# A change to a kernel

A Trainium2 kernel in raw Bass. Each change is traced through the code before it is run; then its result is given, and at the end why.

## The inputs

The reference program's inputs, by name, type and shape:

~~~text
x: float32 [16, 112, 256]
ctx_1024: float32 [16, 375, 256]
mask_1x1xSxS2_if1: int32 [1, 1, 112, 375]
mask_BxS2_bf1: bool [16, 375]
L0_attn_Wqkv: float32 [256, 768]
L0_attn_bqkv: float32 [768]
L0_attn_Wproj: float32 [256, 256]
L0_attn_bproj: float32 [256]
L0_attn_gamma: float32 []
L0_xattn_W_q: float32 [256, 256]
L0_xattn_W_k: float32 [256, 256]
L0_xattn_W_v: float32 [256, 256]
L0_xattn_W_o: float32 [256, 256]
L0_ffn_gate_w: float32 [256, 8]
L0_ffn_gate_b: float32 [8]
L0_ffn_w1: float32 [8, 256, 1024]
L0_ffn_b1: float32 [8, 1024]
L0_ffn_w2: float32 [8, 1024, 256]
L0_ffn_b2: float32 [8, 256]
L0_ffn_ws1: float32 [256, 1024]
L0_ffn_bs1: float32 [1024]
L0_ffn_ws2: float32 [1024, 256]
L0_ffn_bs2: float32 [256]
L1_attn_Wq: float32 [256, 256]
L1_attn_bq: float32 [256]
L1_attn_Wk: float32 [256, 256]
L1_attn_bk: float32 [256]
L1_attn_Wv: float32 [256, 256]
L1_attn_bv: float32 [256]
L1_attn_Wo: float32 [256, 256]
L1_attn_bo: float32 [256]
L1_attn_J_attn: float32 [16, 16, 16]
L1_attn_lambda_attn: float32 []
L1_xattn_W_q: float32 [256, 256]
L1_xattn_b_q: float32 [256]
L1_xattn_W_kv: float32 [256, 512]
L1_xattn_b_kv: float32 [512]
L1_xattn_W_o: float32 [256, 256]
L1_xattn_b_o: float32 [256]
L1_ffn_q_w: float32 [1024, 256]
L1_ffn_k_w: float32 [1024, 256]
L1_ffn_v_w: float32 [64, 256, 128]
L1_ffn_o_w: float32 [64, 128, 256]
L1_ffn_sel_v_w: float32 [64, 256]
L1_ffn_sel_o_w: float32 [64, 256]
L1_ffn_route_scale: float32 [1]
~~~

## The kernel

This version passes the check below. Parts that the changes do not touch are left out, as marked.

~~~python
from contextlib import ExitStack
import concourse.bass as bass
from concourse import mybir
F32 = mybir.dt.float32
F32R = mybir.dt.float32r
U8 = mybir.dt.uint8
I32 = mybir.dt.int32
BF16 = mybir.dt.bfloat16
ALU = mybir.AluOpType
ACT = mybir.ActivationFunctionType
AX = mybir.AxisListType
B, T, D = 16, 112, 256
TOK = B * T
P = 128
DC = D // P
S2 = 375
KT, KP = 3, 125
CB = 4
NC = B // CB
CT = CB * T
ST = 2 * P
H, HD = 16, 16
EPS = 1e-5
NEG = 4.0e9
ds = bass.ds
# ... lines 26 to 42 left out
    def sem(self, name):
        self.sems.append(self.nc.alloc_semaphore(f"{self.name}_{name}"))
        return self.sems[-1]
    def block(self):
        return self.stack.enter_context(self.nc.Block())
class Chain:
    def __init__(self, engine, sem, base=0):
        self.engine, self.sem, self.base, self.n = engine, sem, base, 0
    def link(self, instruction, passed=None):
        self.n += 1
        instruction.then_inc(self.sem, 1)
        if passed is None:
            self.engine.wait_ge(self.sem, self.base + self.n)
        else:
            wait_apart(self.engine, passed, (self.sem, self.base + self.n))
def wait(engine, sem, count):
    if not isinstance(count, int) or count > 0:
        engine.wait_ge(sem, count)
def wait_apart(engine, passed, *waits):
    for sem, count in waits:
        wait(engine, sem, count)
    if not all(isinstance(count, int) for sem, count in waits):
        engine.sem_inc(passed, 1)
def split_product(nc, out, w, x, first=True, last=True):
    nc.tensor.matmul(out, w[0], x[0], start=first, stop=False)
    nc.tensor.matmul(out, w[0], x[1], start=False, stop=False)
    return nc.tensor.matmul(out, w[1], x[0], start=False, stop=last)
def rows(ap, n):
    return ap.rearrange("(a n) -> a n", a=1).broadcast_to([n, ap.shape[0]])
def column(ap, m):
    return ap[m * P:(m + 1) * P].rearrange("(p a) -> p a", a=1)
def stage_load(nc, x_in, x, xt, ident, pairs, gate):
    with Stage(nc, "load") as s:
        ps = s.banks("ps", 4)
        loaded = [s.sem(f"loaded{c}") for c in range(NC)]
        pairs_loaded, ident_zero, ident_ready = s.sem("pairs_loaded"), s.sem("ident_zero"), s.sem("ident_ready")
        transposed, xt_ready = s.sem("transposed"), s.sem("xt_ready")
# ... lines 80 to 97 left out
        def _(pe):
            pe.wait_ge(ident_ready, 1)
            for c in range(NC):
                pe.wait_ge(loaded[c], 16)
                for d in range(DC):
                    n = c * DC + d
                    if n >= 4:
                        pe.wait_ge(xt_ready, n - 3)
# ... lines 106 to 110 left out
        def _(act):
            for n in range(NC * DC):
                c, d = n // DC, n % DC
                act.wait_ge(transposed, n + 1)
                nc.scalar.copy(xt[:, d, c * CT:(c + 1) * CT], ps[:, n % 4, 0:CT]).then_inc(xt_ready, 1)
def stage_decay_attention(nc, x, xt, ident, w, wp, qk_bias, v_bias, y_bias, gam, ahead):
    with Stage(nc, "decay") as s:
        power = s.sb("power", [T, T])
        mask = s.sb("mask", [T, T])
        half = s.sb("half", [T, CB])
        xs = s.sb("xs", [P, DC, CT])
        qk = s.sb("qk", [P, 4, CT])
        v = s.sb("v", [T, CB, D])
        sc = s.sb("sc", [T, CB, T])
        mx = s.sb("mx", [T, CB])
        e = s.sb("e", [T, CB, T])
        rs = s.sb("rs", [T, CB])
        ri = s.sb("ri", [T, CB])
        pr = s.sb("pr", [T, CB, T])
        pt = s.sb("pt", [T, CB, T])
        o = s.sb("o", [P, DC, CT])
        y = s.sb("y", [T, CB, D])
        st = s.sb("st", [T, CB, 6])
        mv = s.sb("mv", [T, CB, 2])
        var = s.sb("var", [T, CB])
        rstd = s.sb("rstd", [T, CB])
        xn = s.sb("xn", [T, CB, D])
        ps = s.banks("ps", 8)
        act_passed, dve_passed = s.sem("act_passed"), s.sem("dve_passed")
        mask_ready, pool_chain = s.sem("mask_ready"), s.sem("pool_chain")
        half_ready = s.sem("half_ready")
        xs_ready, qk_done, v_done, qk_ready = (s.sem(n) for n in ("xs_ready", "qk_done", "v_done", "qk_ready"))
        chain = s.sem("chain")
# ... lines 144 to 157 stand in the diff
                sp.dma_start(tile, source).then_inc(sem, 16)
        @block.gpsimd
        def _(pool):
            c = Chain(pool, pool_chain)
            pool.memset(half[:], -0.5).then_inc(half_ready, 1)
            c.link(pool.iota(power[:], pattern=[[-1, T]], base=0, channel_multiplier=1,
                             allow_small_or_imprecise_dtypes=True))
            c.link(pool.tensor_scalar_max(power[:], power[:], 0.0))
            c.link(pool.tensor_tensor(mask[:], gam[:].broadcast_to([T, T]), power[:], ALU.pow))
            pool.affine_select(out=mask[:], in_=mask[:], compare_op=ALU.is_ge, fill=0.0, base=0,
                               pattern=[[-1, T]], channel_multiplier=1).then_inc(mask_ready, 1)
            with pool.Fori(0, NC) as c:
                pool.wait_ge(var_ready, c + 1)
                pool.tensor_tensor(rstd[:], var[:], half[:], ALU.pow).then_inc(rstd_ready, 1)
                pool.wait_ge(xn_ready, c + 1)
# ... lines 173 to 186 stand in the diff
                    for k in range(DC):
                        last = nc.tensor.matmul(ps[0:T, 4 + j // 2, (j % 2) * D:(j % 2 + 1) * D],
                                                xs[:, k, j * T:(j + 1) * T], w[:, k, 2 * D:3 * D],
                                                start=k == 0, stop=k == DC - 1)
                last.then_inc(v_done, 1)
            def turn_out(c):
# ... lines 193 to 199 stand in the diff
                pe.wait_ge(qk_ready, 4 * c + 4)
                for j in range(CB):
                    for k in range(DC):
# ... lines 203 to 218 stand in the diff
                        last = nc.tensor.matmul(ps[:, d, j * T:(j + 1) * T], v[:, j, d * P:(d + 1) * P],
# ... lines 220 to 232 stand in the diff
        def _(act):
            def queries_keys(c):
                for m in range(4):
                    act.wait_ge(qk_done, 4 * c + m + 1)
                    if m == 0:
                        wait(act, s_done, c)
                    nc.scalar.activation(qk[:, m, :], ps[:, m, 0:CT], ACT.Identity,
                                         bias=qk_bias[:, m:m + 1]).then_inc(qk_ready, 1)
# ... lines 241 to 259 stand in the diff
            nc.scalar.copy(xs[:], xt[:, :, 0:CT]).then_inc(xs_ready, 1)
            queries_keys(0)
            over_chunks(act, step)
            store_turned(NC - 1)
        @block.vector
        def _(dve):
            def values(c, ch):
# ... lines 267 to 293 stand in the diff
                for j in range(CB):
# ... lines 295 to 309 stand in the diff
            over_chunks(dve, step)
def stage_cross_attention(nc, name, x, xt, ident, ctx, wraw, w_loaded, cx_raw, ctx_loaded, transposed, constants,
                          const_loaded, mask, mask_by_batch, ahead):
    with Stage(nc, name) as s:
        QW, KW, VW, OW = range(4)
        wt = [s.sb(f"w{n}", [P, DC, D]) for n in range(4)]
        w = [wt[n] if transposed[n] else wraw[:, n] for n in range(4)]
        biases = constants is not None
        qk_bias, v_bias, o_bias = constants or (s.sb("qk_bias", [P, 2, DC]), s.sb("v_bias", [P, D]), s.sb("o_bias", [T, D]))
        half = s.sb("half", [T, 1])
        cx = s.sb("cx", [P, DC, S2])
        PAIR = 2 * HD
        KEYS = S2 + S2 % 2
        ks = s.sb("ks", [P, 2 * DC, S2], F32R)
        qs = s.sb("qs", [P, 2 * DC, T], F32R)
        k_dram = [s.dram(f"k_dram{b}", [2 * D, S2]) for b in range(2)]
        q_dram = [s.dram(f"q_dram{b}", [2 * D, T]) for b in range(2)]
        kk = [s.sb(f"k{b}", [3 * PAIR, H // 2, KEYS], F32R) for b in range(2)]
        q = [s.sb(f"q{b}", [3 * PAIR, H // 2, 2, T], F32R) for b in range(2)]
# ... lines 329 to 331 left out
        NB = 8
        sc = s.sb("sc", [T, NB, S2])
        mn = [s.sb(f"mn{b}", [T, H]) for b in range(2)]
        pr = s.sb("pr", [T, NB, S2])
        rs = [s.sb(f"rs{b}", [T, H]) for b in range(2)]
        pt = s.sb("pt", [KP, NB, KT * T])
        osb = s.sb("osb", [P, 4 * T])
        ri = s.sb("ri", [T, H])
# ... lines 340 to 347 left out
        ps = s.banks("ps", 8)
        FRONT, SCORES, TURNED, OUT, TAIL = 0, 2, 4, 6, 7
        dve_passed, sp_passed, pool_passed = s.sem("dve_passed"), s.sem("sp_passed"), s.sem("pool_passed")
# ... lines 351 to 356 left out
        x_stored = s.sem("x_stored")
        s_done, s_max, exped, t_done = (s.sem(n) for n in ("s_done", "s_max", "exped", "t_done"))
# ... lines 359 to 361 left out
        xn_ready, xt_done, xt_ready, chain = (s.sem(n) for n in ("xn_ready", "xt_done", "xt_ready", "chain"))
        CHAIN = 5
# ... lines 364 to 374 left out
        def over_batches(engine, batch):
            batch(0, 0, "first")
            with engine.Fori(0, (B - 4) // 2) as i:
# ... lines 378 to 392 left out
        def wait_front_read(engine, g, u):
# ... lines 394 to 399 left out
            if u in (C0, C1):
                engine.wait_ge(f_act, act_count(g, u))
            else:
                engine.wait_ge(f_dve, dve_count(g, u))
        def wait_turned_read(engine, b, h):
# ... lines 405 to 408 left out
            engine.wait_ge(pt_act if h % 2 == 1 else pt_dve, b * (H // 2) + h // 2 + 1)
        @block.sync
        def _(sp):
            def load_context(b, parity):
                if not (isinstance(b, int) and b < 2):
                    wait_apart(sp, sp_passed, (f_done, done_count(b - 3, C1)))
                sp.dma_start(cx_raw[parity], ctx[ds(b, 1)].rearrange("a (k p) d -> p (a k) d", p=KP))\
                  .then_inc(ctx_loaded[parity], 16)
            def load_mask(b, parity):
                wait_apart(sp, sp_passed, (mask_ready, b - 1))
                sp.dma_start(mask_raw[parity][:], mask[ds(b, 1)].broadcast_to([T, S2]))\
# ... lines 420 to 429 left out
            def stack(b, parity):
                wait_apart(sp, sp_passed, (q_stored, (b + 1) * 16))
                wait_apart(sp, sp_passed, (s_done, (b - 1) * H))
# ... lines 433 to 445 left out
            if not mask_by_batch:
                sp.dma_start(mask_raw[0][:], mask).then_inc(mask_loaded[0], 16)
# ... lines 448 to 465 left out
            batch(0, 0, "first")
            with sp.Fori(0, (B - 6) // 2) as i:
# ... lines 468 to 476 left out
        def _(pool):
# ... lines 478 to 489 left out
            def convert_mask(b, parity):
                wait_apart(pool, pool_passed, (mask_loaded[parity], (b - parity) * 8 + 16), (s_max, (b - 1) * H))
                pool.tensor_scalar(masked[parity][:], mask_raw[parity][:], -1.0, NEG * 1e20, ALU.add, ALU.mult)\
# ... lines 493 to 495 left out
            def batch(b, parity, kind):
                if mask_by_batch and kind != "last":
                    convert_mask(b + 1, 1 - parity)
                if kind != "first":
                    normalise(b - 1)
            def normalise(b):
                pool.wait_ge(var_ready, b + 1)
                pool.tensor_tensor(rstd[:], var[:], half[:], ALU.pow).then_inc(rstd_ready, 1)
                pool.wait_ge(xn_ready, b + 1)
                pool.tensor_copy(x[:, ds(b, 1), :], xn[:].unsqueeze(1)).then_inc(x_stored, 1)
            over_batches(pool, batch)
            normalise(B - 1)
        @block.tensor
        def _(pe):
# ... lines 510 to 518 left out
            def front(g, parity, u):
# ... lines 520 to 533 left out
                elif u == Q:
                    for m in range(DC):
                        for k in range(DC):
                            last = nc.tensor.matmul(bank[:, m * T:(m + 1) * T],
                                                    w[QW][:, k, m * P:(m + 1) * P], xt[:, k, ds((g + 1) * T, T)],
# ... lines 539 to 546 left out
            def scores(b, parity, h):
# ... lines 548 to 552 left out
                nc.tensor.matmul(ps[0:T, SCORES + h % 2, 0:KEYS], q[parity][:, h // 2, h % 2, :],
                                 kk[parity][:, h // 2, :], start=True, stop=True).then_inc(s_done, 1)
            def turn(b, h):
                pe.wait_ge(exped, b * H + h + 1)
                wait_turned_read(pe, b, h - 2)
                for t in range(KT):
                    last = nc.tensor.transpose(ps[0:KP, TURNED + h % 2, t * T:(t + 1) * T],
                                               pr[:, h % NB, t * KP:(t + 1) * KP], ident[0:T, 0:T])
                last.then_inc(t_done, 1)
            def values(b, parity, g):
                wait_turned_read(pe, b, g * QUAD + QUAD - 2)
                wait_turned_read(pe, b, g * QUAD + QUAD - 1)
                if g == 0:
                    wait(pe, o_read, b)
                for t in range(KT):
                    for j in range(QUAD):
                        h = g * QUAD + j
                        last = nc.tensor.matmul(ps[j * 32:j * 32 + 32, OUT, g * T:(g + 1) * T], vv[parity][:, t, h, :],
                                                pt[:, h % NB, t * T:(t + 1) * T], start=t == 0, stop=t == KT - 1)
                last.then_inc(pv_done, 1)
            def tail(b, part):
# ... lines 574 to 590 left out
                else:
                    pe.wait_ge(xn_ready, b + 1)
                    for k in range(DC):
                        last = nc.tensor.transpose(ps[:, TAIL, k * T:(k + 1) * T], xn[:, k * P:(k + 1) * P], ident[0:T, 0:T])
                    last.then_inc(xt_done, 1)
            TAIL_AT = {6: 0, 8: 1, 10: 2, 14: 3}
            FRONT_AT = {2: V0, 4: V1, 6: V2, 7: C0, 8: C1, 10: Q, 12: K0, 14: K1}
            def batch(b, parity, kind):
                first, units = kind == "first", units_of(kind)
                for i in range(H):
# ... lines 601 to 603 left out
                    elif not first:
# ... lines 605 to 608 left out
                    if not first and i in TAIL_AT:
                        tail(b - 1, TAIL_AT[i])
                    if i in VALUES_AT:
                        values(b, parity, VALUES_AT[i])
                    elif i in VALUES_OF_LAST and not first:
                        values(b - 1, 1 - parity, VALUES_OF_LAST[i])
# ... lines 615 to 621 left out
            for g in VALUES_OF_LAST.values():
                values(B - 1, 1, g)
# ... lines 624 to 626 left out
        def _(act):
# ... lines 628 to 649 left out
            def exponent(b, parity, h):
                act.wait_ge(s_max, b * H + h + 1)
                wait(act, t_done, b * H + h - NB + 1)
                nc.scalar.activation(pr[:, h % NB, :], sc[:, h % NB, :], ACT.Exp, bias=mn[parity][:, h:h + 1],
                                     scale=-1.0, accum_out=rs[parity][:, h:h + 1]).then_inc(exped, 1)
# ... lines 655 to 658 left out
            def tail(b, part):
# ... lines 660 to 666 left out
                else:
                    act.wait_ge(xt_done, b + 1)
                    nc.scalar.copy(xt[:, :, ds(b * T, T)], ps[:, TAIL, 0:DC * T].rearrange("p (a b) -> p a b", a=DC))\
                        .then_inc(xt_ready, 1)
            TAIL_AT = {5: 0, 9: 1, 15: 2}
            FRONT_AT = {7: C0, 8: C1, 10: Q, 12: K0, 14: K1}
            def batch(b, parity, kind):
                first, units = kind == "first", units_of(kind)
                for i in range(H):
                    if not first and TAIL_AT.get(i) == 0:
                        tail(b - 1, 0)
                    if (i - EL) % 2 == 1:
                        if i >= EL:
                            evacuate(b, i - EL)
                        elif not first:
# ... lines 682 to 685 left out
                    if not first and TAIL_AT.get(i, 0) > 0:
# ... lines 687 to 697 left out
        def _(dve):
            pre = Chain(dve, chain)
# ... lines 700 to 703 left out
            if not mask_by_batch:
                dve.wait_ge(mask_loaded[0], 16)
                pre.link(nc.vector.tensor_scalar(masked[0][:], mask_raw[0][:], 0, NEG, ALU.not_equal, ALU.mult))
                pre.link(nc.vector.tensor_scalar_add(masked[0][:], masked[0][:], -NEG))
            before = pre.n
            def front(g, parity, u):
# ... lines 710 to 716 left out
                else:
                    dve.wait_ge(f_act, act_count(g, u))
                    if u == Q:
                        for m in range(DC):
                            last = nc.vector.scalar_tensor_tensor(out=qs[:, DC + m, :], in0=bank[:, m * T:(m + 1) * T],
                                                                  scalar=qk_bias[:, 0, m:m + 1],
                                                                  in1=qs[:, m, :].bitcast(F32),
                                                                  op0=ALU.add, op1=ALU.subtract)
                    else:
                        last = nc.vector.scalar_tensor_tensor(out=ks[:, DC + u - K0, :], in0=bank[:, 0:S2],
                                                              scalar=qk_bias[:, 1, u - K0:u - K0 + 1],
                                                              in1=ks[:, u - K0, :].bitcast(F32),
                                                              op0=ALU.add, op1=ALU.subtract)
                last.then_inc(f_dve, 1)
            def maximum(b, parity, h):
                wait_apart(dve, dve_passed, (s_done, b * H + h + 1), (exped, b * H + h - NB + 1))
# ... lines 733 to 740 left out
            def tail(b, parity, part, ch):
                if part == 0:
                    dve.wait_ge(exped, b * H + H)
                    ch.link(nc.vector.reciprocal(ri[:], rs[parity][:]))
                    dve.wait_ge(t1_done, b + 1)
                    nc.vector.tensor_tensor(otok[:], ps[0:T, TAIL, :].rearrange("p (h e) -> p h e", e=32)[:, :, 0:HD],
                                            ri[:].unsqueeze(2).broadcast_to([T, H, HD]), ALU.mult).then_inc(otok_ready, 1)
# ... lines 748 to 754 left out
                else:
                    dve.wait_ge(rstd_ready, b + 1)
                    wait(dve, x_stored, b)
                    nc.vector.tensor_scalar(xn[:], y[:], mv[:, 0:1], rstd[:], ALU.subtract, ALU.mult).then_inc(xn_ready, 1)
            TAIL_AT = {7: 0, 11: 1, 13: 2}
            FRONT_AT = {5: V0, 6: V1, 7: V2, 11: Q, 13: K0, 15: K1}
            def batch(b, parity, kind):
                first, units = kind == "first", units_of(kind)
# ... lines 763 to 789 left out
def stage_coupled_attention(nc, x, xt, ident, wraw, w_loaded, constants, const_loaded, J, ahead, ahead_turned):
    with Stage(nc, "coupled") as s:
        QW, KW, VW, OW = range(4)
        GH = 4
        G = H // GH
# ... lines 795 to 808 left out
        NB = 2
        sc = s.sb("sc", [T, NB, GH, T])
        mx = s.sb("mx", [T, NB, GH])
        pr = s.sb("pr", [T, NB, GH, T])
        rs = [s.sb(f"rs{b}", [T, H]) for b in range(2)]
        pt = s.sb("pt", [T, NB, GH, T])
        osb = s.sb("osb", [P, 4 * T])
        ri = s.sb("ri", [T, H])
# ... lines 817 to 824 left out
        ps = s.banks("ps", 8)
        FRONT, SCORES, TURNED, OUT, TAIL = 0, 2, 4, 6, 7
        dve_passed, J_loaded = s.sem("dve_passed"), s.sem("J_loaded")
        w_turned, w_ready, J_zero = (s.sem(n) for n in ("w_turned", "w_ready", "J_zero"))
        pool_chain, const_ready, v_zero, x_stored = (s.sem(n) for n in ("pool_chain", "const_ready", "v_zero", "x_stored"))
        xs_ready, qk_done, v_done, j_done = (s.sem(n) for n in ("xs_ready", "qk_done", "v_done", "j_done"))
        qk_ready, tanh_ready, v_ready, qj_ready, k_ready = (s.sem(n) for n in ("qk_ready", "tanh_ready", "v_ready", "qj_ready", "k_ready"))
        s_done, shifted, exped, summed, t_done, pt_ready, pv_done = (
            s.sem(n) for n in ("s_done", "shifted", "exped", "summed", "t_done", "pt_ready", "pv_done"))
        o_read, t1_done, otok_ready, t2_done = (s.sem(n) for n in ("o_read", "t1_done", "otok_ready", "t2_done"))
        o_ready, y_done, var_ready, rstd_ready = (s.sem(n) for n in ("o_ready", "y_done", "var_ready", "rstd_ready"))
        xn_ready, xt_done, xt_ready, chain = (s.sem(n) for n in ("xn_ready", "xt_done", "xt_ready", "chain"))
        CHAIN = G + 5
# ... lines 838 to 859 left out
        def _(pool):
# ... lines 861 to 871 left out
            def normalise(b):
                pool.wait_ge(var_ready, b + 1)
                pool.tensor_tensor(rstd[:], var[:], half[:], ALU.pow).then_inc(rstd_ready, 1)
                pool.wait_ge(xn_ready, b + 1)
                pool.tensor_copy(x[:, ds(b, 1), :], xn[:].unsqueeze(1)).then_inc(x_stored, 1)
# ... lines 877 to 882 left out
        def _(pe):
# ... lines 884 to 917 left out
            def scores(b, parity, g):
# ... lines 919 to 922 left out
                wait(pe, shifted, b * G + g - 1)
# ... lines 924 to 927 left out
                nc.tensor.matmul(bank, qj[parity][:, c, :], knm[parity][:, c, h:h + GH, :].rearrange("p a b -> p (a b)"),
                                 start=False, stop=True).then_inc(s_done, 1)
            def turn(b, g):
                pe.wait_ge(exped, b * G + g + 1)
# ... lines 932 to 935 left out
            def values(b, parity, g):
                pe.wait_ge(pt_ready, b * G + g + 1)
                if g == 0:
                    wait(pe, o_read, b)
                    pe.wait_ge(v_ready, b + 1)
                for j in range(GH):
                    last = nc.tensor.matmul(ps[j * 32:j * 32 + 32, OUT, g * T:(g + 1) * T], vv[parity][:, g * GH + j, :],
                                            pt[:, g % NB, j, :], start=True, stop=True)
                last.then_inc(pv_done, 1)
            def tail(b, part):
# ... lines 946 to 962 left out
                else:
                    pe.wait_ge(xn_ready, b + 1)
                    for k in range(DC):
                        last = nc.tensor.transpose(ps[:, TAIL, k * T:(k + 1) * T], xn[:, k * P:(k + 1) * P], ident[0:T, 0:T])
                    last.then_inc(xt_done, 1)
# ... lines 968 to 1002 left out
        def _(act):
# ... lines 1004 to 1007 left out
            def front(b, parity, u):
                bank = ps[:, FRONT + u % 2, :]
                if u == 0:
                    wait(act, v_done, b)
                    nc.scalar.copy(xs[:], xt[:, :, ds(b * T, T)]).then_inc(xs_ready, 1)
                elif u == 1:
# ... lines 1014 to 1022 left out
                    last.then_inc(qk_ready, 1)
                    act.wait_ge(qk_ready, b + 1)
                    nc.scalar.activation(qn[:], q[parity][:], ACT.Tanh).then_inc(tanh_ready, 1)
                elif u in (2, 3):
                    wait(act, s_done, (b - 1) * G)
# ... lines 1028 to 1036 left out
            def exponent(b, g):
                act.wait_ge(shifted, b * G + g + 1)
                wait(act, t_done, b * G + g - NB + 1)
                wait(act, summed, b * G + g - NB + 1)
                nc.scalar.activation(pr[:, g % NB], sc[:, g % NB], ACT.Exp, scale=0.25).then_inc(exped, 1)
# ... lines 1042 to 1046 left out
            def tail(b, part):
# ... lines 1048 to 1054 left out
                else:
                    act.wait_ge(xt_done, b + 1)
                    nc.scalar.copy(xt[:, :, ds(b * T, T)], ps[:, TAIL, 0:DC * T].rearrange("p (a b) -> p a b", a=DC))\
                        .then_inc(xt_ready, 1)
# ... lines 1059 to 1084 left out
        def _(dve):
# ... lines 1086 to 1089 left out
            def front(b, parity, u):
# ... lines 1091 to 1094 left out
                else:
                    dve.wait_ge(qk_ready, b + 1)
# ... lines 1097 to 1099 left out
            def shift(b, g, ch):
                dve.wait_ge(s_done, b * G + g + 1)
                bank = ps[0:T, SCORES + g % 2, 0:GH * T].rearrange("p (a b) -> p a b", a=GH)
                ch.link(nc.vector.reduce_max(mx[:, g % NB], bank, axis=AX.X))
                wait(dve, exped, b * G + g - NB + 1)
                nc.vector.tensor_tensor(sc[:, g % NB], bank, mx[:, g % NB].unsqueeze(2).broadcast_to([T, GH, T]),
                                        ALU.subtract).then_inc(shifted, 1)
            def total(b, parity, g):
                dve.wait_ge(exped, b * G + g + 1)
                nc.vector.reduce_sum(rs[parity][:, g * GH:(g + 1) * GH], pr[:, g % NB], axis=AX.X).then_inc(summed, 1)
            def tail(b, parity, part, ch):
                if part == 0:
# ... lines 1112 to 1114 left out
                    nc.vector.tensor_tensor(otok[:], ps[0:T, TAIL, :].rearrange("p (h e) -> p h e", e=32)[:, :, 0:HD],
                                            ri[:].unsqueeze(2).broadcast_to([T, H, HD]), ALU.mult).then_inc(otok_ready, 1)
# ... lines 1117 to 1123 left out
                else:
                    dve.wait_ge(rstd_ready, b + 1)
                    wait(dve, x_stored, b)
                    nc.vector.tensor_scalar(xn[:], y[:], mv[:, 0:1], rstd[:], ALU.subtract, ALU.mult).then_inc(xn_ready, 1)
# ... lines 1128 to 1151 left out
def split_tokens(nc, act, dve, xt, xh, xl, high_ready, low_ready):
    for c in range(NC):
        cols = slice(c * CT, (c + 1) * CT)
        if act is not None:
            nc.scalar.copy(xh[:, :, cols], xt[:, :, cols]).then_inc(high_ready, 1)
        if dve is not None:
            dve.wait_ge(high_ready, c + 1)
            nc.vector.tensor_sub(xl[:, :, cols], xt[:, :, cols], xh[:, :, cols].bitcast(F32)).then_inc(low_ready, 1)
# ... lines 1160 to 1179 left out
def stage_experts(nc, x, xt, ident, gw, gb, w1_raw, w2_raw, gates_loaded, w1_loaded, w2_loaded, x_acc, in_place, ahead,
# ... lines 1181 to 1183 left out
    TILES = slot_tiles(E)
# ... lines 1185 to 1191 left out
    with Stage(nc, "experts") as s:
# ... lines 1193 to 1197 left out
        before, ones = s.sb("before", [T, T]), s.sb("ones", [T, T])
# ... lines 1199 to 1233 left out
        ps = s.banks("ps", 8)
# ... lines 1235 to 1237 left out
        gap_ready, exped, comb_ready, comb_turned, comb_t_ready = (
            s.sem(n) for n in ("gap_ready", "exped", "comb_ready", "comb_turned", "comb_t_ready"))
# ... lines 1240 to 1252 left out
        half_ready, norm_chain, var_ready, rstd_ready, x_ready, xt_done, xt_ready = (
            s.sem(n) for n in ("half_ready", "norm_chain", "var_ready", "rstd_ready", "x_ready", "xt_done", "xt_ready"))
# ... lines 1255 to 1330 left out
        def _(pool):
# ... lines 1332 to 1348 left out
            for i, (raw, high, low) in enumerate(w2_pieces(0)):
                pool.wait_ge(w2_high, i + 1)
                pool.tensor_tensor(low, raw, high.bitcast(F32), ALU.subtract).then_inc(w2_low, 1)
# ... lines 1352 to 1377 left out
        def _(pe):
# ... lines 1379 to 1487 left out
            for c in range(NC):
                pe.wait_ge(x_ready, c + 1)
                wait(pe, xt_ready, (c - 1) * DC)
                for k in range(DC):
# ... lines 1492 to 1494 left out
                    last.then_inc(xt_done, 1)
        @block.scalar
        def _(act):
            def split_x(n):
                if n >= 2:
                    act.wait_ge(up_done, (n - 1) * HT)
                if tile_of(n) is None:
                    c = chunk_of(n)
                    nc.scalar.copy(xh[:, n % 2], xt[:, :, c * CT:(c + 1) * CT]).then_inc(x_high, 1)
# ... lines 1504 to 1521 left out
            nc.scalar.copy(lt, ps[:, XT_BANK, 0:CT]).then_inc(lt_ready, 1)
# ... lines 1523 to 1527 left out
            for n in range(ITEMS + 1):
                t = tile_of(n)
                if t is not None:
                    e = act.value_load(owner[0:1, t:t + 1], min_val=0, max_val=E - 1)
                    nc.scalar.copy(b1c[n % 2][:], b1_all[:, ds(e * HT, HT)]).then_inc(bc_ready, 1)
                    act.wait_ge(bc_ready, t + 1)
                for j in range(HT):
# ... lines 1535 to 1543 left out
                    if n == 0 and j == 7:
                        act.wait_ge(gap_ready, 1)
                        nc.scalar.activation(share[:], work[:], ACT.Exp).then_inc(exped, 1)
                    if n == 1 and j in (2, 3, 4, 5):
                        c = j - 2
                        act.wait_ge(comb_turned, c + 1)
                        nc.scalar.copy(comb_t[:, c * CT:(c + 1) * CT], ps[0:E + 1, XT_BANK, 0:CT]).then_inc(comb_t_ready, 1)
# ... lines 1551 to 1568 left out
            for c in range(NC):
                for k in range(DC):
                    act.wait_ge(xt_done, c * DC + k + 1)
                    nc.scalar.copy(xt[:, k, c * CT:(c + 1) * CT], ps[:, (DOWN, UP)[c % 2] + k, 0:CT]).then_inc(xt_ready, 1)
        @block.vector
        def _(dve):
            def routing():
# ... lines 1576 to 1658 left out
                dve.wait_ge(exped, 1)
# ... lines 1660 to 1681 left out
            def take_down(n):
# ... lines 1683 to 1685 left out
                if tile_of(n) is None:
                    c = chunk_of(n)
                    nc.vector.tensor_tensor(y_t[:], banks, xt[:, :, c * CT:(c + 1) * CT], ALU.add).then_inc(y_read, 1)
# ... lines 1689 to 1714 left out
            def statistics(c):
                part = range(c * CB, c * CB + CB)
                for b in part:
                    last = nc.vector.bn_stats(st[:, b, :], x[:, b, :])
                ch.link(last)
                for b in part:
                    last = nc.vector.bn_aggr(mv[:, b, :], st[:, b, :])
                ch.link(last)
                nc.vector.tensor_scalar_add(var[:, c * CB:(c + 1) * CB], mv[:, c * CB:(c + 1) * CB, 1], EPS)\
                    .then_inc(var_ready, 1)
# ... lines 1725 to 1780 left out
        ps = s.banks("ps", 5)
# ... lines 1782 to 1809 left out
def prepare_head(nc, dve, ch, ramp, scale, ex, h, gate, best, second, work, sel1, sel2, chosen, chosen_ready, gts,
# ... lines 1811 to 1820 left out
    nc.vector.tensor_tensor(both[:], sel[0][:, :, 1, :], sel[1][:, :, 1, :], ALU.add).then_inc(both_ready, 1)
# ... lines 1822 to 1881 left out
    ch.link(nc.vector.scalar_tensor_tensor(out=place[:], in0=z[:].unsqueeze(1).broadcast_to([T, B, E]),
                                           scalar=float(ST), in1=place[:], op0=ALU.mult, op1=ALU.add))
# ... lines 1884 to 1892 left out
def stage_switch(nc, x, out, xt, xh, xl, ident, v_raw, v_loaded, qk_raw, qk_loaded, q_w, k_w, v_w, o_w, route_scale, ex,
# ... lines 1894 to 1896 left out
    TILES = slot_tiles(E)
# ... lines 1898 to 1904 left out
    with Stage(nc, "switch") as s:
        scale = s.sb("scale", [T, 1])
        ramp = s.sb("ramp", [T, E])
        before, ones = s.sb("before", [T, T]), s.sb("ones", [T, T])
# ... lines 1909 to 1929 left out
        mx = s.sb("mx", [T, CB])
        sc = s.sb("sc", [T, CB, T])
        pr = s.sb("pr", [T, CB, T])
        pt = s.sb("pt", [T, CB, T])
        rs = s.sb("rs", [T, CB])
        ri = s.sb("ri", [T, CB])
# ... lines 1936 to 1946 left out
        ps = s.banks("ps", 8)
# ... lines 1948 to 1981 left out
        def tiles_at(when, p, b, n):
            at = p * HALVES + 2 * b + n
            first = max((p - 2) * TILES, 0)
# ... lines 1985 to 1997 left out
        def _(sp):
# ... lines 1999 to 2007 left out
            def load_tile(g):
# ... lines 2009 to 2019 left out
                sp.dma_start(ow[i][:].unsqueeze(1), o_w[ds(e, 1)].rearrange("a p d -> p a d")).then_inc(ow_loaded[i], 16)
# ... lines 2021 to 2101 left out
        def _(pe):
# ... lines 2103 to 2120 left out
            def values(h, b, n):
                slot = h * B + b
                if b == 0:
                    pe.wait_ge(vw_low, h * DC + DC)
                wait(pe, (v_act, v_dve)[n], slot)
                for k in range(DC):
                    last = split_product(nc, ps[0:T, VALUES + n, :], [a[:, k, b * T:(b + 1) * T] for a in (xh, xl)],
                                         [a[:, k, n * EH * PW:(n + 1) * EH * PW] for a in vw[h % 2]],
                                         k == 0, k == DC - 1)
                last.then_inc(values_done, 1)
# ... lines 2131 to 2199 left out
        def _(act):
# ... lines 2201 to 2207 left out
            def values(h, b):
                slot = h * B + b
                if b == 0:
                    act.wait_ge(chosen_ready, h + 1)
                wait(act, v_added, slot - 1)
                act.wait_ge(values_done, slot * 2 + 1)
                for e in range(EH):
                    last = nc.scalar.activation(vt[b % 2][:, e, :], ps[0:T, VALUES, e * PW:(e + 1) * PW], ACT.Copy,
                                                scale=chosen[h % 2][:, b, e:e + 1])
                last.then_inc(v_act, 1)
# ... lines 2218 to 2231 left out
            def store_turned(g):
                act.wait_ge(turned, g + 1)
                wait(act, prod_done, g - 1)
                nc.scalar.copy(ct[g % 2][:], ps[:, x_bank(g), 0:ST]).then_inc(ct_ready, 1)
# ... lines 2236 to 2267 left out
        def _(dve):
# ... lines 2269 to 2278 left out
            def values(h, b):
                slot = h * B + b
                dve.wait_ge(values_done, slot * 2 + 2)
                dve.wait_ge(v_act, slot + 1)
                for e in range(EH):
                    part = vt[b % 2][:, e, :]
                    last = nc.vector.scalar_tensor_tensor(out=part, in0=ps[0:T, VALUES + 1, e * PW:(e + 1) * PW],
                                                          scalar=chosen[h % 2][:, b, EH + e:EH + e + 1], in1=part,
                                                          op0=ALU.mult, op1=ALU.add)
                last.then_inc(v_dve, 1)
                dve.wait_ge(v_dve, slot + 1)
                nc.vector.tensor_tensor(v_half[:], vt[b % 2][:, 0:EH // 2, :], vt[b % 2][:, EH // 2:EH, :], ALU.add)\
                    .then_inc(v_added, 1)
                dve.wait_ge(v_added, slot + 1)
                wait(dve, c_done, (h - 1) * NC + b // CB + 1)
                nc.vector.tensor_tensor(v[:, b, :], v_half[:, 0, :], v_half[:, 1, :], ALU.add).then_inc(v_ready, 1)
# ... lines 2295 to 2323 left out
            def statistics(c):
                part = range(c * CB, c * CB + CB)
                dve.wait_ge(combined, LAST + (c + 1) * CB)
                for b in part:
                    last = nc.vector.bn_stats(st[:, b, :], x[:, b, :])
                norm.link(last)
                for b in part:
                    last = nc.vector.bn_aggr(mv[:, b, :], st[:, b, :])
                norm.link(last)
                nc.vector.tensor_scalar_add(var[:, c * CB:(c + 1) * CB], mv[:, c * CB:(c + 1) * CB, 1], EPS)\
                    .then_inc(var_ready, 1)
            def normalise(c):
                dve.wait_ge(rstd_ready, c + 1)
                for b in range(c * CB, c * CB + CB):
                    last = nc.vector.tensor_scalar(x[:, b, :], x[:, b, :], mv[:, b, 0:1], rstd[:, b:b + 1],
                                                   ALU.subtract, ALU.mult)
                last.then_inc(row_ready, 1)
# ... lines 2341 to 2391 left out
def build(nc, i, out, stages=(1, 2, 3, 4, 5, 6)):
    with Stage(nc, "all") as s:
        x = s.sb("x", [T, B, D])
        xt = s.sb("xt", [P, DC, TOK])
# ... lines 2396 to 2424 left out
        if 1 in stages:
            with Stage(nc, "first") as f:
                w, wp = f.sb("w", [P, DC, 3 * D]), f.sb("wp", [P, DC, D])
                qk_bias, gamma = f.sb("qk_bias", [P, 4]), f.sb("gamma", [T, 1])
                v_bias, y_bias = f.sb("v_bias", [T, D]), f.sb("y_bias", [T, D])
# ... lines 2430 to 2504 left out
~~~

## The check

Each version is built for the chip and then run in the instruction-level simulator with its race detector on. The run must end, and the outputs must be finite and agree with the reference within bounds. A version can fail by a data race, a semaphore race, a deadlock, NaN or inf, wrong values, a read of memory that it has not written, or a refusal by the build. The simulator fills memory that was never written with NaN and refuses most reads of bytes that still belong to an earlier tile.

## Change 1, to the kernel above

~~~diff
--- before.py
+++ after.py
@@ -144,14 +144,12 @@
         s_done, shifted, exped, normed = s.sem("s_done"), s.sem("shifted"), s.sem("exped"), s.sem("normed")
         t_done, pt_ready, o_done, o_ready = (s.sem(n) for n in ("t_done", "pt_ready", "o_done", "o_ready"))
         y_done, var_ready, rstd_ready, xn_ready = (s.sem(n) for n in ("y_done", "var_ready", "rstd_ready", "xn_ready"))
-        xt_done, xt_ready, x_stored = s.sem("xt_done"), s.sem("xt_ready"), s.sem("x_stored")
+        xt_done, xt_ready, x_stored, y_added = (s.sem(n) for n in ("xt_done", "xt_ready", "x_stored", "y_added"))
         block = s.block()
-        CHAIN = 12
+        CHAIN = 11
         def over_chunks(engine, step):
-            step(0, True, False)
-            with engine.Fori(1, NC - 1) as c:
-                step(c, False, False)
-            step(NC - 1, False, True)
+            for c in range(NC):
+                step(c, c == 0, c == NC - 1)
         @block.sync
         def _(sp):
             for tile, source, sem in ahead:
@@ -173,14 +171,16 @@
                 pool.tensor_copy(x[:, ds(c * CB, CB), :], xn[:]).then_inc(x_stored, 1)
         @block.tensor
         def _(pe):
-            def project(c):
+            def project_queries_keys(c):
                 pe.wait_ge(xs_ready, c + 1)
                 for m in range(4):
+                    if m == 2:
+                        wait(pe, y_added, c - 1)
                     for k in range(DC):
                         last = nc.tensor.matmul(ps[:, m, 0:CT], w[:, k, m * P:(m + 1) * P], xs[:, k, :],
                                                 start=k == 0, stop=k == DC - 1)
                     last.then_inc(qk_done, 1)
-                wait(pe, xt_ready, DC * c - DC)
+            def project_values(c):
                 if isinstance(c, int) and c == 1:
                     pe.wait_ge(chain, CB)
                 for j in range(CB):
@@ -193,7 +193,7 @@
                 pe.wait_ge(xn_ready, c + 1)
                 for d in range(DC):
                     for j in range(CB):
-                        last = nc.tensor.transpose(ps[:, 4 + d, j * T:(j + 1) * T],
+                        last = nc.tensor.transpose(ps[:, 2 + d, j * T:(j + 1) * T],
                                                    xn[:, j, d * P:(d + 1) * P], ident[0:T, 0:T])
                     last.then_inc(xt_done, 1)
             def step(c, first, last_chunk):
@@ -203,16 +203,18 @@
                         last = nc.tensor.matmul(ps[0:T, 6, j * T:(j + 1) * T], qk[:, k, j * T:(j + 1) * T],
                                                 qk[:, 2 + k, j * T:(j + 1) * T], start=k == 0, stop=k == DC - 1)
                 last.then_inc(s_done, 1)
-                if not first:
-                    turn_out(c - 1)
                 if not last_chunk:
-                    project(c + 1)
+                    project_queries_keys(c + 1)
+                    project_values(c + 1)
+                    pe.wait_ge(qk_ready, 4 * c + 8)
+                    if not first:
+                        turn_out(c - 1)
                 pe.wait_ge(normed, c + 1)
                 for j in range(CB):
                     last = nc.tensor.transpose(ps[0:T, 7, j * T:(j + 1) * T], pr[:, j, :], ident[0:T, 0:T])
                 last.then_inc(t_done, 1)
-                if not last_chunk:
-                    pe.wait_ge(qk_ready, 4 * c + 8)
+                if last_chunk:
+                    turn_out(c - 1)
                 pe.wait_ge(pt_ready, c + 1)
                 for d in range(DC):
                     for j in range(CB):
@@ -220,13 +222,15 @@
                                                 pt[:, j, :], start=True, stop=True)
                     last.then_inc(o_done, 1)
                 pe.wait_ge(o_ready, DC * c + DC)
+                wait(pe, xt_ready, DC * c)
                 for j in range(CB):
                     for k in range(DC):
                         last = nc.tensor.matmul(ps[0:T, 2 + j // 2, (j % 2) * D:(j % 2 + 1) * D],
                                                 o[:, k, j * T:(j + 1) * T], wp[:, k, :],
                                                 start=k == 0, stop=k == DC - 1)
                 last.then_inc(y_done, 1)
-            project(0)
+            project_queries_keys(0)
+            project_values(0)
             over_chunks(pe, step)
             turn_out(NC - 1)
         @block.scalar
@@ -241,19 +245,22 @@
             def store_turned(c):
                 for d in range(DC):
                     wait_apart(act, act_passed, (xt_done, DC * c + d + 1))
-                    nc.scalar.copy(xt[:, d, ds(c * CT, CT)], ps[:, 4 + d, 0:CT]).then_inc(xt_ready, 1)
+                    nc.scalar.copy(xt[:, d, ds(c * CT, CT)], ps[:, 2 + d, 0:CT]).then_inc(xt_ready, 1)
             def step(c, first, last_chunk):
                 if not last_chunk:
                     wait_apart(act, act_passed, (v_done, c + 1))
                     nc.scalar.copy(xs[:], xt[:, :, ds((c + 1) * CT, CT)]).then_inc(xs_ready, 1)
-                if not first:
-                    store_turned(c - 1)
+                if first:
+                    queries_keys(c + 1)
                 act.wait_ge(shifted, c + 1)
                 nc.scalar.activation(e[:], sc[:], ACT.Exp, scale=1.0 / 16.0).then_inc(exped, 1)
-                if not last_chunk:
+                if not first and not last_chunk:
                     queries_keys(c + 1)
+                    store_turned(c - 1)
                 act.wait_ge(t_done, c + 1)
                 nc.scalar.copy(pt[:].rearrange("p a b -> p (a b)"), ps[0:T, 7, 0:CT]).then_inc(pt_ready, 1)
+                if last_chunk:
+                    store_turned(c - 1)
                 for d in range(DC):
                     act.wait_ge(o_done, DC * c + d + 1)
                     nc.scalar.copy(o[:, d, :], ps[:, d, 0:CT]).then_inc(o_ready, 1)
@@ -267,27 +274,12 @@
                 dve.wait_ge(v_done, c + 1)
                 for j in range(CB):
                     ch.link(nc.vector.tensor_add(v[:, j, :], ps[0:T, 4 + j // 2, (j % 2) * D:(j % 2 + 1) * D], v_bias[:]))
-            def step(c, first, last_chunk):
-                ch = Chain(dve, chain, CB + c * CHAIN)
-                dve.wait_ge(s_done, c + 1)
-                ch.link(nc.vector.tensor_tensor(sc[:], ps[0:T, 6, 0:CT].rearrange("p (a b) -> p a b", a=CB),
-                                                mask[:].unsqueeze(1).broadcast_to([T, CB, T]), ALU.mult))
-                ch.link(nc.vector.reduce_max(mx[:], sc[:], axis=AX.X))
-                nc.vector.tensor_tensor(sc[:], sc[:], mx[:].unsqueeze(2).broadcast_to([T, CB, T]),
-                                        ALU.subtract).then_inc(shifted, 1)
-                dve.wait_ge(exped, c + 1)
-                ch.link(nc.vector.reduce_sum(rs[:], e[:], axis=AX.X))
-                ch.link(nc.vector.reciprocal(ri[:], rs[:]))
-                nc.vector.tensor_tensor(pr[:], e[:], ri[:].unsqueeze(2).broadcast_to([T, CB, T]),
-                                        ALU.mult).then_inc(normed, 1)
-                ch.link(nc.vector.tensor_tensor(y[:], x[:, ds(c * CB, CB), :],
-                                                y_bias[:].unsqueeze(1).broadcast_to([T, CB, D]), ALU.add))
-                if not last_chunk:
-                    dve.wait_ge(o_done, DC * c + DC)
-                    values(c + 1, ch)
+            def add_output(c):
                 dve.wait_ge(y_done, c + 1)
-                ch.link(nc.vector.tensor_add(y[:].rearrange("p (a b) d -> p a (b d)", a=2), ps[0:T, 2:4, :],
-                                             y[:].rearrange("p (a b) d -> p a (b d)", a=2)))
+                nc.vector.tensor_add(y[:].rearrange("p (a b) d -> p a (b d)", a=2), ps[0:T, 2:4, :],
+                                     y[:].rearrange("p (a b) d -> p a (b d)", a=2)).then_inc(y_added, 1)
+                dve.wait_ge(y_added, c + 1)
+            def statistics(c, ch):
                 for j in range(CB):
                     last = nc.vector.bn_stats(st[:, j, :], y[:, j, :])
                 ch.link(last, dve_passed)
@@ -295,15 +287,49 @@
                     last = nc.vector.bn_aggr(mv[:, j, :], st[:, j, :])
                 ch.link(last)
                 nc.vector.tensor_scalar_add(var[:], mv[:, :, 1], EPS).then_inc(var_ready, 1)
+            def normalise(c):
                 dve.wait_ge(rstd_ready, c + 1)
-                if not first:
-                    dve.wait_ge(xt_done, DC * c)
+                wait(dve, xt_done, DC * c)
+                wait(dve, x_stored, c)
                 for j in range(CB):
                     last = nc.vector.tensor_scalar(xn[:, j, :], y[:, j, :], mv[:, j, 0:1], rstd[:, j:j + 1],
                                                    ALU.subtract, ALU.mult)
                 last.then_inc(xn_ready, 1)
-                dve.wait_ge(x_stored, c + 1)
-                assert ch.n == CHAIN - (CB if last_chunk else 0), ch.n
+            def probabilities(c, ch):
+                dve.wait_ge(exped, c + 1)
+                ch.link(nc.vector.reduce_sum(rs[:], e[:], axis=AX.X))
+                ch.link(nc.vector.reciprocal(ri[:], rs[:]))
+                nc.vector.tensor_tensor(pr[:], e[:], ri[:].unsqueeze(2).broadcast_to([T, CB, T]),
+                                        ALU.mult).then_inc(normed, 1)
+            def step(c, first, last_chunk):
+                ch = Chain(dve, chain, CB if first else CB + 9 + c * CHAIN - CHAIN)
+                dve.wait_ge(s_done, c + 1)
+                ch.link(nc.vector.tensor_tensor(sc[:], ps[0:T, 6, 0:CT].rearrange("p (a b) -> p a b", a=CB),
+                                                mask[:].unsqueeze(1).broadcast_to([T, CB, T]), ALU.mult))
+                ch.link(nc.vector.reduce_max(mx[:], sc[:], axis=AX.X))
+                nc.vector.tensor_tensor(sc[:], sc[:], mx[:].unsqueeze(2).broadcast_to([T, CB, T]),
+                                        ALU.subtract).then_inc(shifted, 1)
+                if not first:
+                    add_output(c - 1)
+                if last_chunk:
+                    probabilities(c, ch)
+                if not first:
+                    statistics(c - 1, ch)
+                if not last_chunk:
+                    probabilities(c, ch)
+                if not first:
+                    normalise(c - 1)
+                    dve.wait_ge(xn_ready, c)
+                ch.link(nc.vector.tensor_tensor(y[:], x[:, ds(c * CB, CB), :],
+                                                y_bias[:].unsqueeze(1).broadcast_to([T, CB, D]), ALU.add))
+                if not last_chunk:
+                    dve.wait_ge(o_done, DC * c + DC)
+                    values(c + 1, ch)
+                else:
+                    add_output(c)
+                    statistics(c, ch)
+                    normalise(c)
+                assert ch.n == (9 if first else 9 if last_chunk else CHAIN), ch.n
             values(0, Chain(dve, chain))
             dve.wait_ge(mask_ready, 1)
             dve.wait_ge(half_ready, 1)
~~~

### Trace

1. Hunks in order.
- Hunk 1: new semaphore `y_added`; `CHAIN` 12 to 11; `over_chunks` is a Python loop over c = 0..3, so all counts in its steps are ints.
- Hunk 2: `project` splits in two; new `wait(pe, y_added, c - 1)` at m == 2; `wait(pe, xt_ready, DC * c - DC)` is removed.
- Hunk 3: `turn_out` writes banks 2, 3 instead of 4, 5.
- Hunk 4: PE step order: scores, projections, `qk_ready >= 4c+8`, `turn_out(c-1)`; on the last chunk `turn_out` follows `t_done`.
- Hunk 5: `wait(pe, xt_ready, DC * c)` before the y matmuls (banks 2, 3).
- Hunk 6: `store_turned` reads banks 2, 3; ACT order changes.
- Hunks 7, 8: DVE defers the output add, statistics and normalise by one chunk; chain bases change.

2. Chain counts. `values(0)` gives 4 links. Step 0, base 4: 2 (sc, mx) + 2 (rs, ri) + 1 (y) + 4 (values) = 9, ending at 13. Step 1, base 4+9+11-11 = 13: 2+2+2+1+4 = 11, ending at 24. Step 2, base 24, ends at 35. Step 3, base 4+9+33-11 = 35: 2+2+2+1+2 = 9. The asserts hold and every base equals the running count.

3. Banks 2, 3 against the deferred `add_output`. y(c) is written at the end of PE step c and read by `add_output(c)` in DVE step c+1. PE step c+1 runs `project_queries_keys(c+2)`, and at m == 2 waits `y_added >= c+1`, the count set by `add_output(c)`. With numbers: step 1 calls it with 2 and waits 1; step 2 calls it with 3 and waits 2; step 0 calls it with 1 and waits 0, with no y written yet. Can this hang? `add_output(c)` needs only `s_done >= c+2` and `y_done >= c+1`, both issued earlier on PE, so it is reached.

4. `turn_out(c-1)` in middle steps overwrites banks 2, 3 holding keys of chunk c+1. The line `pe.wait_ge(qk_ready, 4 * c + 8)` precedes it: 12 at c = 1, 16 at c = 2, all four evacuations done. `store_turned(c-1)` reads after `xt_done`, and the y matmuls wait `xt_ready >= DC*c`: 2, 4, 6 for c = 1, 2, 3, the count after `store_turned(c-1)`.

5. Last chunk: PE step 3 has no `y_added` wait; can `turn_out(2)` overwrite y(2) before `add_output(2)` reads it? `turn_out(2)` waits `xn_ready >= 3`, set by `normalise(2)`, which follows `add_output(2)` and its `dve.wait_ge(y_added, c + 1)`. The final `turn_out(3)` waits `xn_ready >= 4`, after `add_output(3)`. Deadlock test: DVE `probabilities(3)` gives `normed` 4, PE gives `t_done` 4, ACT copies pt. `normalise(2)` needs `xt_done >= 4` (turn_out(1), PE step 2) and `x_stored >= 2`; then `turn_out(2)`, `store_turned(2)`, o matmuls, o copies, `xt_ready >= 6`, y(3). No cycle forms.

6. Middle-step deadlock, c = 1. PE: scores(1), then `project_queries_keys(2)`, which needs `xs_ready` 3; ACT copies xs after `v_done >= 2` (PE step 0). ACT runs exp(1) after `shifted` 2, then `queries_keys(2)`. PE passes `qk_ready` 12 and needs `xn_ready` 1. DVE: `add_output(0)`, `statistics(0)`, `probabilities(1)` (exped 2 is given), `normalise(0)` with `rstd_ready` 1 and both int-zero waits skipped. `turn_out(0)` runs, ACT stores it, `normed` 2 is already set, and the step completes. Step 0 runs `queries_keys(1)` before exp(0); it needs only `xs_ready` 2, `qk_done` and `s_done` 1.

7. Banks 4, 5, after removal of the `xt_ready` wait. `project_values(c+1)` overwrites what `values(c)` reads. For argument 1: `pe.wait_ge(chain, CB)`. For argument 2 (PE step 1): `values(1)` ends DVE step 0 with each link waited, `add_output(0)` comes later, and PE has passed `y_added >= 1` just before. Argument 3 rests on `y_added >= 2` the same way. PE's `chain >= 4` wait sits on a semaphore incremented only by DVE, each link waited in turn, so one increment meets it.

8. Banks 0, 1, 6, 7. o matmuls of step c follow `qk_ready >= 4c+8` (step 3: 16 at the head of the step). Projections in step c follow `o_ready >= DC*(c-1)+DC` waited in step c-1. scores(c+1) into bank 6 follow `normed >= c+1`, after the linked mask multiply of chunk c. The transpose into bank 7 at step c follows `pt_ready >= c` waited in step c-1.

9. `v`: `values(c+1)` waits `o_done >= DC*c+DC`. The o matmuls of step c read v(c), written in DVE step c-1 with links waited, ahead of `normed` c+1, which PE waits.

10. `sc`, `e`, `pr`. DVE writes sc(c+1) after `exped >= c+1` in `probabilities(c)`. exp(c+1) overwrites `e` after `shifted` c+2; the `pr` write of chunk c that reads `e` increments `normed`, PE waits it, and `s_done` c+2 follows, which DVE waits. The same `s_done` wait puts the `pr`(c+1) write after PE's transposes of pr(c), matmuls completing in program order as the Trainium skill, "TensorE: Matmul & The Clock Gate", states.

11. `y`, `st`, `mv`, `var`, `rstd`, `xn`.
- The y preload of chunk c follows `dve.wait_ge(xn_ready, c)`, so `normalise(c-1)` has finished reading y. The increment sits on the last of four instructions, and the Vector queue is strict FIFO per the Trainium skill, "PSUM — Partial Sum Buffer".
- `bn_stats` reads y after the `y_added` self-wait.
- `statistics(c)` rewrites `mv` and `var`: `normalise(c-1)` was waited by `xn_ready`, and Pool's read of `var` by `rstd_ready >= c`.
- Pool rewrites `rstd` after `var_ready` c+1, and itself waited `xn_ready >= c` in the prior trip.
- `xn` rewrite: `xt_done >= DC*c` covers `turn_out(c-1)`, `x_stored >= c` covers the Pool copy. `normalise(3)` needs `xt_done` 6 and `x_stored` 3, both reachable.
- In step 3, `statistics(3)` follows `normalise(2)` with `xn_ready >= 3` waited and `rstd_ready >= 3` seen.

12. `x` and `xt`. DVE reads x chunk c in step c; Pool writes that chunk after `xn_ready >= c+1`, later than the linked read. Pool's write of chunk c-1 may overlap the read of chunk c; the columns are disjoint, but Pool's slice `ds(c * CB, CB)` is still register-based inside `pool.Fori`. The removed `dve.wait_ge(x_stored, c + 1)` ordered these before. At run time the byte ranges are j in [4c-4, 4c) against [4c, 4c+4), with no shared byte. ACT reads xt chunk c+1 before `store_turned(c+1)` writes it, with waits on `qk_done` between that follow `xs_ready`. The final `x_stored` 4 is not waited inside the stage; the block exit in `Stage` is not printed.

13. `xs` copy at step c waits `v_done >= c+1`, after all reads of xs(c). `qk` rewrite waits `s_done >= c+1`. `wait_apart` with int counts skips the `passed` increments, which no printed line waits on. Operands and shapes are unchanged; no space is added.

14. Weighing. No ordering gap, count mismatch or cycle was found in the printed lines. The riskiest new access is the key projection into banks 2, 3 while y of an earlier chunk awaits the deferred add, closed by `wait(pe, y_added, c - 1)`; next is `turn_out(2)` on the last chunk, closed by `pe.wait_ge(xn_ready, c + 1)`. The forecast is a pass.

Verdict before the run: it passes the check (chance of passing: 85 in 100).

### Result

The version passed the check.

## Why change 1 passed

A near version failed with a data race:

~~~text
RaceCondition: Single-core race (core 0)
WRITE(decay_y) without proper synchronization with prior op READ(decay_y) which is DVE instruction #32, but this WRITE is only synchronized with DVE instructions through #30.
Prior Instruction I-626 : DVE TensorScalarPtr out=[dt.float32@decay_xn_set:[[1024, 112], [1, 256]]] in=[dt.float32@decay_y_set:[[1024, 112], [1, 256]], dt.float32@decay_mv_set:[[8, 112], [1, 1]], dt.float32@decay_rstd_set:[[4, 112], [1, 1]]] op0=AluOpType.subtract reverse0=False op1=AluOpType.mult reverse1=False apply_transpose=False is_tensor_scalar_addr=False is_scalar_tensor_tensor=False is_tensor_tensor_scan=False negate_second_output=False 
[cut]
~~~

From that version to this one:

~~~diff
--- before.py
+++ after.py
@@ -149,8 +149,6 @@
         CHAIN = 11
         def over_chunks(engine, step):
-            step(0, True, False)
-            with engine.Fori(1, NC - 1) as c:
-                step(c, False, False)
-            step(NC - 1, False, True)
+            for c in range(NC):
+                step(c, c == 0, c == NC - 1)
         @block.sync
         def _(sp):
@@ -293,5 +291,5 @@
                 dve.wait_ge(rstd_ready, c + 1)
                 wait(dve, xt_done, DC * c)
-                wait_apart(dve, dve_passed, (x_stored, c))
+                wait(dve, x_stored, c)
                 for j in range(CB):
                     last = nc.vector.tensor_scalar(xn[:, j, :], y[:, j, :], mv[:, j, 0:1], rstd[:, j:j + 1],
@@ -322,4 +320,5 @@
                 if not first:
                     normalise(c - 1)
+                    dve.wait_ge(xn_ready, c)
                 ch.link(nc.vector.tensor_tensor(y[:], x[:, ds(c * CB, CB), :],
                                                 y_bias[:].unsqueeze(1).broadcast_to([T, CB, D]), ALU.add))
~~~

The change defers `normalise(c - 1)` into Vector step c, so its four `tensor_scalar` instructions, which read `y[:, j, :]`, now stand directly in front of the preload that writes `y[:]` from `x` and `y_bias`. In the kernel before the change the same preload came in the next step, behind the waited links of `sc` and `mx` and behind `dve.wait_ge(x_stored, c + 1)`.

The line that keeps it right is `dve.wait_ge(xn_ready, c)`. `normalise(c - 1)` puts `then_inc(xn_ready, 1)` on its last instruction, so the count is 1, 2, 3 in steps 1, 2, 3, and the preload waits for exactly that.

The near version lacks this line. Its message reports a write of `decay_y` against a read of `decay_y` by a `TensorScalarPtr` with output `decay_xn` and inputs `y`, `mv`, `rstd`, which is `normalise`. The writer is cut from the message, but the count names it: the Vector engine issues 15 instructions through step 0, so in step 1 #30 is the linked `reciprocal` and #32 is the first `tensor_scalar` of `normalise(0)`. The preload is the next write of `y`, and every later write follows its waited link.

The rule comes from the message: a Vector write must be synchronized with an earlier Vector read of the same bytes, and queue order does not count. The Trainium skill, "VectorE: DVE Perf Modes", measures the same-engine read-after-write hazard; harm on a chip without the line is unsettled (not run).

The trace in hindsight. Step 11 decided it, with the preload following `dve.wait_ge(xn_ready, c)`; step 14 ranked two PSUM accesses above it.



Step 13 is false in "Operands and shapes are unchanged" as to operands: `turn_out` and `store_turned` move from banks 4, 5 to banks 2, 3, as step 1 records.

Step 12 rested on the left-out `Stage` exit for `x_stored` 4, and on the run-time byte ranges for Pool's register-based slice of `x` beside the Vector read. The pass settles both for the simulator only.

To carry over. When a stage is deferred so that an instruction reading a buffer lands directly before one on the same engine that overwrites it, check between them for a wait that proves the reader complete, or an explicit drain, with the count recomputed per trip.
